# Graph attention with hop aggregation, then two kernel-similarity graph layers

A Trainium2 kernel in raw Bass, and a series of changes to it. Each change is traced through the code, then its result is given.

The kernel runs an attention block over the batches and then a block of similarity layers over pairs of batches, each written as one instruction stream per engine. Most matrix products run on the Tensor engine in three passes over operands split into a high part and a low part: the Scalar or Vector engine makes the high part by rounding, and the Vector engine or GpSimd subtracts it to get the low part. The Sync engine loads inputs and stores results, and work for the next batch or pair is started inside the current trip. Two-slot buffers such as `ring` and `e` are reused by index parity. Semaphores, counted per batch or per step and attached to the producing instructions, order the hand-overs inside each block, including those between two instructions of one engine.

## The inputs

The reference program's inputs, by name, type and shape:

~~~text
x: float32 [32, 256, 512]
adj: float32 [256, 256]
L0_gnn_wq: float32 [256]
L0_gnn_wk: float32 [256]
L0_gnn_bm: float32 [256]
L1_gnn_bias: float32 [512]
L2_gnn_W_lang: float32 [512, 512]
L2_gnn_W_grav: float32 [512, 512]
L2_gnn_W_V: float32 [512, 512]
L2_gnn_W_O: float32 [512, 512]
L2_gnn_gate_logit: float32 []
L2_gnn_log_sigma: float32 []
L3_gnn_W_lang: float32 [512, 512]
L3_gnn_W_grav: float32 [512, 512]
L3_gnn_W_V: float32 [512, 512]
L3_gnn_W_O: float32 [512, 512]
L3_gnn_gate_logit: float32 []
L3_gnn_log_sigma: float32 []
~~~

## The kernel

This version passes the check below. Parts that the changes do not touch are left out, as marked.

~~~python
from contextlib import ExitStack
import concourse.bass as bass
from concourse import mybir
F32 = mybir.dt.float32
F32R = mybir.dt.float32r
ALU = mybir.AluOpType
ACT = mybir.ActivationFunctionType
AX = mybir.AxisListType
P = 128
LN_EPS = 1e-5
DEG_EPS = 1e-8
SLOPE = 0.01
HI, LO = 0, 1
PASSES = ((HI, HI), (LO, HI), (HI, LO))
def attention_and_hop(nc, setup, x, adj, adjT, columns, bias, out):
    BATCH, C, N = x.shape
    NC, NN = C // P, N // P
    YW = C + 2
    ident, ones, ones_r = setup["ident"], setup["ones"], setup["ones_r"]
    with ExitStack() as ctx:
        def sb(name, shape, dt=F32):
            return ctx.enter_context(nc.sbuf_tensor("a_" + name, shape, dt))
        def ps(name, shape):
            return ctx.enter_context(nc.psum_tensor("a_" + name, shape, F32))
        def sem(name):
            return ctx.enter_context(nc.semaphore("a_" + name))
# ... lines 27 to 35 left out
        nhalf = sb("nhalf", [P, 4])
        spare = sb("spare", [P, 1])
        x_in = sb("x_in", [P, NC, N])
        x2 = sb("x2", [P, 2, NC, N], F32R)
        x_res = sb("x_res", [P, NC, N])
# ... lines 41 to 71 left out
        qbank = ps("qbank", [P, P])
        const_loaded = sem("const_loaded")
        const_step = sem("const_step")
        adjq_ready = sem("adjq_ready")
        wk_ready = sem("wk_ready")
        hop_ready = sem("hop_ready")
        nhalf_ready = sem("nhalf_ready")
        x_loaded = sem("x_loaded")
        xres_loaded = sem("xres_loaded")
        x_hi = sem("x_hi")
# ... lines 82 to 94 left out
        e_hi = sem("e_hi")
        e_lo_even = sem("e_lo_even")
        e_lo_odd = sem("e_lo_odd")
        agg_step = sem("agg_step")
        rden_ready = sem("rden_ready")
# ... lines 100 to 109 left out
        xb_ready = sem("xb_ready")
        hop_full = sem("hop_full")
        s1_ready = sem("s1_ready")
        y_ready = sem("y_ready")
        y_stored = sem("y_stored")
        def nodes(ap):
            return ap.rearrange("(c p) f -> p c f", p=P)
        block = ctx.enter_context(nc.Block())
        @block.sync
        def _(sp):
            def load_x(j):
                sp.dma_start(x_in[:], nodes(x[j])).then_inc(x_loaded, 16)
            load_x(0)
            sp.dma_start(adjq[:, :, 0:C], nodes(adjT)).then_inc(const_loaded, 16)
            sp.dma_start(cols[:], columns).then_inc(const_loaded, 16)
            sp.dma_start(adjn[:], nodes(adj)).then_inc(const_loaded, 16)
            sp.dma_start(biasb[:], bias.partition_broadcast(P)).then_inc(const_loaded, 16)
            def step(j, coming):
                sp.wait_ge(s0_ready, NC * j)
                sp.dma_start(x_res[:], nodes(x[j])).then_inc(xres_loaded, 16)
                sp.wait_ge(x_lo, j + 1)
                load_x(coming)
                sp.wait_ge(y_ready, NC * j + NC)
                sp.dma_start(nodes(out[j]), yout[:]).then_inc(y_stored, 16)
            with sp.Fori(0, BATCH - 1) as j:
                step(j, j + 1)
            step(BATCH - 1, 0)
            sp.wait_ge(y_stored, 16 * BATCH)
            sp.wait_ge(x_loaded, 16 * BATCH + 16)
        @block.gpsimd
        def _(pool):
            nc.gpsimd.memset(nhalf[:], -0.5).then_inc(nhalf_ready, 1)
            pool.wait_ge(nhalf_ready, 1)
            def split_x(n):
                pool.wait_ge(x_hi, n + 1)
                nc.gpsimd.tensor_tensor(x2[:, LO], x_in[:], x2[:, HI].bitcast(F32), ALU.subtract).then_inc(x_lo, 1)
            def e_low(n, c):
                pool.wait_ge(e_hi, NN * n + c + 1)
                nc.gpsimd.tensor_tensor(e2[:, LO, c], e[:, c % 2], e2[:, HI, c].bitcast(F32),
                                        ALU.subtract).then_inc(e_lo_odd, 1)
            def norm_scalars(which, j):
                pool.wait_ge(ve_ready, 4 * j + 2 * which + 2)
                nc.gpsimd.tensor_tensor(rstd[:, which], ve[:, which], nhalf[:, 0:NC], ALU.pow).then_inc(ln_step, 1)
                pool.wait_ge(ln_step, 4 * j + 2 * which + 1)
                nc.gpsimd.tensor_tensor(nmr[:, which], nmean[:, which], rstd[:, which], ALU.mult).then_inc(ln_step, 1)
            split_x(0)
            for c in (1, 3):
                e_low(0, c)
            with pool.Fori(0, BATCH) as j:
                split_x(j + 1)
                for c in range(NC):
                    pool.wait_ge(relu_ready, NC * j + c + 1)
                    if c == 0:
                        pool.wait_ge(xres_loaded, 16 * j + 16)
                    nc.gpsimd.tensor_tensor(s0[:, c], orelu[:, c], x_res[:, c], ALU.add).then_inc(s0_ready, 1)
                norm_scalars(0, j)
                for c in range(NC):
                    pool.wait_ge(x1_ready, NC * j + c + 1)
                    nc.gpsimd.tensor_tensor(xb[:, c], x1[:, c], biasb[:], ALU.add).then_inc(xb_ready, 1)
                for c in (1, 3):
                    e_low(j + 1, c)
                norm_scalars(1, j)
        @block.scalar
        def _(act):
            def y_high(n):
                for c in range(NN):
                    act.wait_ge(y_full, NN * n + c + 1)
                    nc.scalar.activation(y2[:, HI, c], ring[:, c % 2, 0:C], ACT.Copy).then_inc(y_hi, 1)
            def exponentials(n):
                act.wait_ge(q_step, 5 * n + 4)
                nc.scalar.activation(ea[:], qs[:], ACT.Exp).then_inc(qexp_ready, 1)
                nc.scalar.activation(eb[:], qs[:], ACT.Exp, scale=SLOPE).then_inc(qexp_ready, 1)
                for i, scale in ((0, 1.0 - SLOPE), (1, SLOPE - 1.0)):
                    act.wait_ge(karg_ready, 2 * n + i + 1)
                    nc.scalar.activation(kexp[:, i], karg[:, i], ACT.Exp, scale=scale).then_inc(kexp_ready, 1)
            def e_first(n, c):
                if c == 0:
                    act.wait_ge(kexp_ready, 2 * n + 1)
                    act.wait_ge(qexp_ready, 2 * n + 2)
                nc.scalar.activation(e1[:, c % 2], kexp[:, 0], ACT.Copy, scale=ea[:, c:c + 1]).then_inc(e1_ready, 1)
            def e_high(n, c):
                act.wait_ge(e_ready, NN * n + c + 1)
                if c == 0:
                    act.wait_ge(agg_step, NN * n)
                nc.scalar.activation(e2[:, HI, c], e[:, c % 2], ACT.Copy).then_inc(e_hi, 1)
            def e_chunks(n):
                e_first(n, 0)
                e_first(n, 1)
                e_high(n, 0)
                e_first(n, 2)
                e_high(n, 1)
                e_first(n, 3)
                e_high(n, 2)
                e_high(n, 3)
            y_high(0)
            exponentials(0)
            e_chunks(0)
            with act.Fori(0, BATCH) as j:
                for c in range(NC):
                    act.wait_ge(o_ready, NC * j + c + 1)
                    nc.scalar.activation(orelu[:, c], o[:, c], ACT.Relu, bias=cols[:, 2, c:c + 1]).then_inc(relu_ready, 1)
                y_high(j + 1)
                act.wait_ge(ln_step, 4 * j + 2)
                for c in range(NC):
                    nc.scalar.activation(x1[:, c], s0[:, c], ACT.Identity, bias=nmr[:, 0, c:c + 1],
                                         scale=rstd[:, 0, c:c + 1]).then_inc(x1_ready, 1)
                exponentials(j + 1)
                e_chunks(j + 1)
                act.wait_ge(ln_step, 4 * j + 4)
                act.wait_ge(y_stored, 16 * j)
                for c in range(NC):
                    nc.scalar.activation(yout[:, c], s1[:, c], ACT.Identity, bias=nmr[:, 1, c:c + 1],
                                         scale=rstd[:, 1, c:c + 1]).then_inc(y_ready, 1)
        @block.vector
        def _(dve):
            steps = [0]
            def step(ins):
                steps[0] += 1
                ins.then_inc(const_step, 1)
                dve.wait_ge(const_step, steps[0])
            step(nc.vector.memset(adjq[:, :, C + 1:C + 2], 0.0))
            dve.wait_ge(const_loaded, 16 * 4)
            step(nc.vector.tensor_copy(adjq[:, :, C], cols[:, 0]))
            step(nc.vector.tensor_copy(adjq2[:, HI], adjq[:]))
            nc.vector.tensor_tensor(adjq2[:, LO], adjq[:], adjq2[:, HI].bitcast(F32),
                                    ALU.subtract).then_inc(adjq_ready, 1)
            def x_high(n):
                dve.wait_ge(x_loaded, 16 * n + 16)
                dve.wait_ge(k_full, n)
                nc.vector.tensor_copy(x2[:, HI], x_in[:]).then_inc(x_hi, 1)
            x_high(0)
            for c in range(NC):
                step(nc.vector.tensor_scalar(wkb[:, c], ones[:], cols[:, 1, c:c + 1], None, ALU.mult))
            step(nc.vector.tensor_copy(wkb2[:, HI], wkb[:]))
            nc.vector.tensor_tensor(wkb2[:, LO], wkb[:], wkb2[:, HI].bitcast(F32), ALU.subtract).then_inc(wk_ready, 1)
            step(nc.vector.tensor_tensor(hop[:], adjn[:], adjn[:], ALU.mult))
            step(nc.vector.tensor_copy(hop2[:, HI], hop[:]))
            nc.vector.tensor_tensor(hop2[:, LO], hop[:], hop2[:, HI].bitcast(F32), ALU.subtract).then_inc(hop_ready, 1)
            def y_low(n):
                for c in range(NN):
                    dve.wait_ge(y_hi, NN * n + c + 1)
                    nc.vector.tensor_copy(qcol[:, c:c + 1], ring[:, c % 2, C:C + 1]).then_inc(q_copied, 1)
                    nc.vector.tensor_tensor(y2[:, LO, c], ring[:, c % 2, 0:C], y2[:, HI, c].bitcast(F32),
                                            ALU.subtract).then_inc(y_lo, 1)
            def q_diagonal(n):
                dve.wait_ge(q_copied, NN * n + NN)
                nc.vector.tensor_reduce(qtop[:], qcol[:], AX.X, ALU.max).then_inc(q_step, 1)
                dve.wait_ge(q_step, 5 * n + 1)
                nc.vector.tensor_scalar(qdiag[:], ident[:], qtop[:], None, ALU.mult).then_inc(q_step, 1)
            def q_and_k(n):
                dve.wait_ge(q_full, n + 1)
                nc.vector.tensor_reduce(qmax[:], qbank[:], AX.X, ALU.max).then_inc(q_step, 1)
                dve.wait_ge(q_step, 5 * n + 3)
                nc.vector.tensor_scalar(qs[:], qcol[:], qmax[:], None, ALU.subtract).then_inc(q_step, 1)
                dve.wait_ge(k_full, n + 1)
                dve.wait_ge(kexp_ready, 2 * n)
                nc.vector.tensor_scalar(karg[:, 0], kbank[:], qmax[:], 0.0, ALU.add, ALU.min).then_inc(karg_ready, 1)
                nc.vector.tensor_scalar(karg[:, 1], kbank[:], qmax[:], 0.0, ALU.add, ALU.max).then_inc(karg_ready, 1)
                nc.vector.tensor_copy(qdiag[:, 0:1], qmax[:]).then_inc(q_step, 1)
            def e_max(n, c):
                dve.wait_ge(e1_ready, NN * n + c + 1)
                if c == 0:
                    dve.wait_ge(kexp_ready, 2 * n + 2)
                if c % 2 == 0:
                    dve.wait_ge(e_lo_even, 2 * n + c // 2)
                else:
                    dve.wait_ge(e_lo_odd, 2 * n + c // 2)
                nc.vector.scalar_tensor_tensor(out=e[:, c % 2], in0=kexp[:, 1], scalar=eb[:, c:c + 1],
                                               in1=e1[:, c % 2], op0=ALU.mult, op1=ALU.max).then_inc(e_ready, 1)
            def e_low(n, c):
                dve.wait_ge(e_hi, NN * n + c + 1)
                nc.vector.tensor_tensor(e2[:, LO, c], e[:, c % 2], e2[:, HI, c].bitcast(F32),
                                        ALU.subtract).then_inc(e_lo_even, 1)
            def e_chunks(n):
                e_max(n, 0)
                e_max(n, 1)
                e_low(n, 0)
                e_max(n, 2)
                e_max(n, 3)
                e_low(n, 2)
            def row_stats(which, j, ready):
                for c in range(NC):
                    dve.wait_ge(ready, NC * j + c + 1)
                    nc.vector.bn_stats(stats[:, which, c], (s0, s1)[which][:, c]).then_inc(stats_ready, 1)
                dve.wait_ge(stats_ready, 2 * NC * j + NC * which + NC)
                nc.vector.memset(spare[:], 0.0)
                for c in range(NC):
                    nc.vector.bn_aggr(mv[:, which, c], stats[:, which, c]).then_inc(mv_ready, 1)
                dve.wait_ge(mv_ready, 2 * NC * j + NC * which + NC)
                nc.vector.tensor_scalar(ve[:, which], mv[:, which, :, 1], LN_EPS, None, ALU.add).then_inc(ve_ready, 1)
                nc.vector.tensor_scalar(nmean[:, which], mv[:, which, :, 0], -1.0, None, ALU.mult).then_inc(ve_ready, 1)
            y_low(0)
            q_diagonal(0)
            q_and_k(0)
            e_chunks(0)
            with dve.Fori(0, BATCH) as j:
                x_high(j + 1)
                dve.wait_ge(agg_step, NN * j + NN)
                nc.vector.reciprocal(rden[:], agg[:, 2]).then_inc(rden_ready, 1)
                dve.wait_ge(rden_ready, j + 1)
                for c in range(NC):
                    nc.vector.tensor_tensor(o[:, c], agg[:, c], rden[:], ALU.mult).then_inc(o_ready, 1)
                y_low(j + 1)
# ... lines 313 to 331 left out
        def _(pe):
# ... lines 333 to 344 left out
            def keys(n):
                pe.wait_ge(karg_ready, 2 * n)
                mm = 0
                for l, r in PASSES:
                    for k in range(NC):
                        ins = nc.tensor.matmul(kbank[:], wkb2[:, l, k], x2[:, r, k],
                                               start=(mm == 0), stop=(mm == 3 * NC - 1))
                        mm += 1
                ins.then_inc(k_full, 1)
            def spread_q(n):
                pe.wait_ge(q_step, 5 * n + 2)
                nc.tensor.matmul(qbank[:], ones[:], qdiag[:], start=True, stop=True).then_inc(q_full, 1)
# ... lines 357 to 361 left out
            pe.wait_ge(hop_ready, 1)
            with pe.Fori(0, BATCH) as j:
                pe.wait_ge(o_ready, NC * j)
                pe.wait_ge(y_lo, NN * j + NN)
                for c in range(NN):
                    pe.wait_ge(e_hi, NN * j + c + 1)
                    if c % 2:
                        pe.wait_ge(e_lo_odd, 2 * j + c // 2 + 1)
                    else:
                        pe.wait_ge(e_lo_even, 2 * j + c // 2 + 1)
                    for i in range(NC):
                        for l, r in PASSES:
# ... lines 374 to 395 left out
def kernel_similarity_layers(nc, setup, adj, wlT, wgT, wv, woT, gate, log_sigma, out):
    LAYERS = wlT.shape[0]
    BATCH, C, D = out.shape
    B = 2
    NC, ND = C // P, D // P
    PAIRS = BATCH // B
    ROWS = B * C
    BC = B * NC
    ident, ones_r = setup["ident"], setup["ones_r"]
    with ExitStack() as ctx:
        def sb(name, shape, dt=F32):
            return ctx.enter_context(nc.sbuf_tensor("l_" + name, shape, dt))
        def ps(name, shape):
            return ctx.enter_context(nc.psum_tensor("l_" + name, shape, F32))
        def sem(name):
            return ctx.enter_context(nc.semaphore("l_" + name))
        stage_a = sb("stage_a", [P, ND, D])
        stage_b = sb("stage_b", [P, ND, D])
        wz2 = [sb("wl2", [P, 2, ND, D], F32R), sb("wg2", [P, 2, ND, D], F32R)]
        wvo2 = sb("wvo2", [P, 2, ND, D], F32R)
        adj_off = sb("adj_off", [P, NC, C])
        gate_in = sb("gate_in", [P, LAYERS])
        sigma_in = sb("sigma_in", [P, LAYERS])
        small = sb("small", [P, 8])
        spare = sb("spare", [P, 1])
        inv_s2 = sb("inv_s2", [P, 1])
        w_l = sb("w_l", [P, 1])
        expo = sb("expo", [P, BC])
        x_tr = sb("x_tr", [P, BC, D])
        x_res = sb("x_res", [P, BC, D])
        xT2 = sb("xT2", [P, 2, ND, ROWS], F32R)
        z2 = [sb("zl2", [P, 2, ND, ROWS], F32R), sb("zg2", [P, 2, ND, ROWS], F32R)]
        v2 = sb("v2", [P, 2, BC, D], F32R)
        sq = sb("sq", [P, 2, BC])
        sqm = sb("sqm", [P, BC])
        rn = sb("rn", [P, BC])
        gbias = sb("gbias", [P, BC])
        diag = sb("diag", [P, 2, BC, P])
        diag2 = sb("diag2", [P, 2, 2, BC, P], F32R)
        adj_r = sb("adj_r", [P, B, NC, C])
        e_g = sb("e_g", [P, BC, C])
        t_l = sb("t_l", [P, BC, C])
# ... lines 438 to 455 left out
        tbank = ps("tbank", [P, NC, C])
        consts_loaded = sem("consts_loaded")
        const_step = sem("const_step")
        expo_ready = sem("expo_ready")
        vo_loaded = sem("vo_loaded")
        z_loaded = sem("z_loaded")
        wvo_full = sem("wvo_full")
        w_hi = sem("w_hi")
        w_lo = sem("w_lo")
        scalar_exp = sem("scalar_exp")
        scalar_step = sem("scalar_step")
# ... lines 467 to 482 left out
        adjr_ready = sem("adjr_ready")
        tl_ready = sem("tl_ready")
        eg_ready = sem("eg_ready")
        tg_ready = sem("tg_ready")
# ... lines 487 to 492 left out
        kt_lo = sem("kt_lo")
        s_ready = sem("s_ready")
        stats_ready = sem("stats_ready")
        mv_ready = sem("mv_ready")
        ln_step = sem("ln_step")
        y_ready = sem("y_ready")
        y_stored = sem("y_stored")
        def weight(w):
            return w.rearrange("(k p) e -> p k e", p=P)
        def pair_rows(pair):
            return out.rearrange("(g b) (c p) f -> g p (b c) f", b=B, p=P)[pair]
        SPLITS = 4 * ND
        Z0, V0, T0 = 0, 2 * ND, 2 * ND + BC
        def splits(u, n):
            return ND + SPLITS * u + n
        RING = SPLITS + BC
        TAIL = ("t0", "t1", "k0", "k1", "k2", "t2", "k3", "t3")
        def filled(u, n):
            return ND + RING * u + n
        def tail_at(name):
            return V0 + BC + TAIL.index(name)
        block = ctx.enter_context(nc.Block())
        @block.sync
        def _(sp):
            sp.dma_start(adj_off[:], adj.rearrange("(c p) f -> p c f", p=P)).then_inc(consts_loaded, 16)
            sp.dma_start(gate_in[:], gate.partition_broadcast(P)).then_inc(consts_loaded, 16)
            sp.dma_start(sigma_in[:], log_sigma.partition_broadcast(P)).then_inc(consts_loaded, 16)
            sp.dma_start(x_tr[:], pair_rows(0)).then_inc(xtr_loaded, 16)
            for layer in range(LAYERS):
                if layer:
                    sp.wait_ge(w_lo, 3 * layer)
                sp.dma_start(stage_a[:], weight(wv[layer])).then_inc(vo_loaded, 16)
                sp.dma_start(stage_b[:], weight(woT[layer])).then_inc(vo_loaded, 16)
                if layer == 0:
                    sp.wait_ge(wvo_full, 1)
                    sp.dma_start(stage_a[:], weight(wlT[layer])).then_inc(z_loaded, 16)
                    sp.dma_start(stage_b[:], weight(wgT[layer])).then_inc(z_loaded, 16)
                    sp.wait_ge(w_lo, 3)
                else:
                    sp.wait_ge(wvo_full, layer + 1)
                    sp.dma_start(stage_a[:], weight(wlT[layer])).then_inc(z_loaded, 16)
                    sp.dma_start(stage_b[:], weight(wgT[layer])).then_inc(z_loaded, 16)
                def step(u, pair, coming):
                    sp.wait_ge(y_stored, 16 * B * u)
                    sp.dma_start(x_res[:], pair_rows(pair)).then_inc(xres_loaded, 16)
                    sp.wait_ge(lo_ready, splits(u, 0))
                    sp.dma_start(x_tr[:], pair_rows(coming)).then_inc(xtr_loaded, 16)
                    for b in range(B):
                        sp.wait_ge(y_ready, BC * u + NC * (b + 1))
                        sp.dma_start(pair_rows(pair)[:, NC * b:NC * (b + 1)],
                                     s[:, NC * b:NC * (b + 1)]).then_inc(y_stored, 16)
                with sp.Fori(0, PAIRS - 1) as pair:
                    step(layer * PAIRS + pair, pair, pair + 1)
                step(layer * PAIRS + PAIRS - 1, PAIRS - 1, 0)
            sp.wait_ge(y_stored, 16 * B * LAYERS * PAIRS)
            sp.wait_ge(xtr_loaded, 16 * (LAYERS * PAIRS + 1))
        @block.gpsimd
        def _(pool):
            nc.gpsimd.memset(expo[:], -0.5).then_inc(expo_ready, 1)
            pool.wait_ge(expo_ready, 1)
            with pool.Fori(0, LAYERS) as layer:
                with pool.Fori(0, PAIRS) as pair:
                    u = layer * PAIRS + pair
                    pool.wait_ge(sqm_ready, u + 1)
# ... lines 557 to 564 left out
        def _(act):
            def high(out_, in_, nth_full, bank):
                act.wait_ge(ring_full, nth_full)
                nc.scalar.activation(out_, ring[:, bank], ACT.Copy).then_inc(hi_ready, 1)
            for t in range(ND):
                high(xT2[:, HI, t], None, t + 1, t % 2)
            with act.Fori(0, LAYERS) as layer:
                act.wait_ge(scalar_step, 6 * layer + 2)
                nc.scalar.activation(small[:, 2:3], small[:, 0:1], ACT.Exp, scale=-1.0).then_inc(scalar_exp, 1)
# ... lines 574 to 577 left out
                for i, stage in enumerate((stage_a, stage_b)):
                    act.wait_ge(z_loaded, 32 * layer + 32)
                    nc.scalar.activation(wz2[i][:, HI], stage[:], ACT.Copy).then_inc(w_hi, 1)
                with act.Fori(0, PAIRS) as pair:
                    u = layer * PAIRS + pair
                    def exps(b):
                        act.wait_ge(sq_added, B * u + b + 1)
                        act.wait_ge(gbias_ready, B * u + b + 1)
                        for c in range(NC):
                            i = NC * b + c
                            nc.scalar.activation(e_g[:, i], gram[:, 1, b, c], ACT.Exp, bias=gbias[:, i:i + 1],
                                                 scale=inv_s2[:]).then_inc(eg_ready, 1)
# ... lines 590 to 608 left out
        def _(dve):
            steps = [0]
            def step(ins):
                steps[0] += 1
                ins.then_inc(const_step, 1)
                dve.wait_ge(const_step, steps[0])
            dve.wait_ge(consts_loaded, 48)
            for c in range(NC):
                block_ = adj_off[:, c, c * P:(c + 1) * P]
                step(nc.vector.tensor_tensor(diag[:, 0, c], block_, ident[:], ALU.mult))
                step(nc.vector.tensor_tensor(block_, block_, diag[:, 0, c], ALU.subtract))
            def low(out_, hi, nth_hi, bank):
                dve.wait_ge(hi_ready, nth_hi)
                nc.vector.tensor_tensor(out_, ring[:, bank], hi.bitcast(F32), ALU.subtract).then_inc(lo_ready, 1)
            for t in range(ND):
                low(xT2[:, LO, t], xT2[:, HI, t], t + 1, t % 2)
            with dve.Fori(0, LAYERS) as layer:
                def scalar(ins, n):
                    ins.then_inc(scalar_step, 1)
                    dve.wait_ge(scalar_step, 6 * layer + n)
# ... lines 629 to 640 left out
                nc.vector.tensor_tensor(wvo2[:, LO], gram[:].rearrange("p g b c f -> p (g b) (c f)"),
                                        wvo2[:, HI].bitcast(F32), ALU.subtract).then_inc(w_lo, 1)
                for i, stage in enumerate((stage_a, stage_b)):
                    dve.wait_ge(w_hi, 3 * layer + 2 + i)
                    nc.vector.tensor_tensor(wz2[i][:, LO], stage[:], wz2[i][:, HI].bitcast(F32),
                                            ALU.subtract).then_inc(w_lo, 1)
                with dve.Fori(0, PAIRS) as pair:
                    u = layer * PAIRS + pair
                    def diagonals(g, b):
                        dve.wait_ge(gram_full, 2 * B * u + B * g + b + 1)
                        for c in range(NC):
                            i = NC * b + c
                            nc.vector.tensor_tensor_reduce(
                                out=diag[:, g, i], in0=gram[:, g, b, c, c * P:(c + 1) * P], in1=ident[:],
                                scale=(1.0, -0.5)[g], scalar=0.0, op0=ALU.mult, op1=ALU.add,
                                accum_out=sq[:, g, i:i + 1]).then_inc(diag_ready, 1)
                    def gaussian_bias(b):
                        of = slice(NC * b, NC * (b + 1))
                        dve.wait_ge(diag_ready, 2 * BC * u + BC + NC * (b + 1))
                        nc.vector.tensor_scalar(gbias[:, of], sq[:, 1, of], inv_s2[:], None,
                                                ALU.mult).then_inc(gbias_ready, 1)
                    def coefs(ins, n):
                        ins.then_inc(coef_step, 1)
                        dve.wait_ge(coef_step, 5 * u + n)
                    def split_diag(g, of, nth, ready, count):
                        dve.wait_ge(ready, count)
                        nc.vector.tensor_copy(diag2[:, g, HI, of], diag[:, g, of]).then_inc(dhi_ready, 1)
                        dve.wait_ge(dhi_ready, (B + 1) * u + nth)
                        nc.vector.tensor_tensor(diag2[:, g, LO, of], diag[:, g, of],
                                                diag2[:, g, HI, of].bitcast(F32), ALU.subtract).then_inc(dlo_ready, 1)
                    def v_low(i):
                        low(v2[:, LO, i], v2[:, HI, i], splits(u, V0 + i + 1), i % 2)
                    def cosines(b):
# ... lines 674 to 677 left out
                        for c in range(NC):
                            i = NC * b + c
                            dve.wait_ge(adjr_ready, BC * u + i + 1)
                            nc.vector.scalar_tensor_tensor(
                                out=t_l[:, i], in0=gram[:, 0, b, c], scalar=0.0, in1=adj_r[:, b, c],
                                op0=ALU.max, op1=ALU.mult, accum_out=deg[:, i:i + 1]).then_inc(tl_ready, 1)
                    def gaussians(b):
                        for c in range(NC):
                            i = NC * b + c
                            dve.wait_ge(eg_ready, BC * u + i + 1)
                            nc.vector.scalar_tensor_tensor(
                                out=t_g[:, i], in0=e_g[:, i], scalar=1.0, in1=adj_off[:, c],
                                op0=ALU.min, op1=ALU.mult, accum_out=deg[:, BC + i:BC + i + 1]).then_inc(tg_ready, 1)
                    def combine(b):
                        for i in range(NC * b, NC * (b + 1)):
                            nc.vector.tensor_scalar(t_g[:, i], t_g[:, i], cnorm[:, BC + i:BC + i + 1], None,
                                                    ALU.mult).then_inc(scaled, 1)
                        for i in range(NC * b, NC * (b + 1)):
                            dve.wait_ge(scaled, BC * u + i + 1)
                            nc.vector.scalar_tensor_tensor(out=km[:, i], in0=t_l[:, i], scalar=cnorm[:, i:i + 1],
                                                           in1=t_g[:, i], op0=ALU.mult, op1=ALU.add).then_inc(k_ready, 1)
                    def x_low(t):
                        low(xT2[:, LO, t], xT2[:, HI, t], splits(u, T0 + t + 1), tail_at(f"t{t}") % 2)
                    def kt_low(b):
                        dve.wait_ge(kt_hi, B * u + b + 1)
                        nc.vector.tensor_tensor(kT2[:, LO, b], tbank[:], kT2[:, HI, b].bitcast(F32),
                                                ALU.subtract).then_inc(kt_lo, 1)
                    def residual(i):
                        at = tail_at(f"k{i}")
                        dve.wait_ge(ring_full, filled(u, at + 1))
                        if i == 0:
                            dve.wait_ge(xres_loaded, 16 * u + 16)
                        if i % NC == 0:
                            dve.wait_ge(y_stored, 16 * B * u)
                        nc.vector.tensor_tensor(s[:, i], ring[:, at % 2], x_res[:, i], ALU.add).then_inc(s_ready, 1)
                    def row_stats(i):
                        dve.wait_ge(s_ready, BC * u + i + 1)
                        nc.vector.bn_stats(stats[:, i], s[:, i]).then_inc(stats_ready, 1)
                    def row_moments(b):
                        of = slice(NC * b, NC * (b + 1))
                        dve.wait_ge(stats_ready, BC * u + NC * (b + 1))
                        nc.vector.memset(spare[:], 0.0)
                        for i in range(NC * b, NC * (b + 1)):
                            nc.vector.bn_aggr(mv[:, i], stats[:, i]).then_inc(mv_ready, 1)
                        dve.wait_ge(mv_ready, BC * u + NC * (b + 1))
                        nc.vector.tensor_scalar(ve[:, of], mv[:, of, 1], LN_EPS, None, ALU.add).then_inc(ve_ready, 1)
                        nc.vector.tensor_scalar(nmean[:, of], mv[:, of, 0], -1.0, None, ALU.mult).then_inc(ve_ready, 1)
                    for i in range(2 * ND):
                        z = z2[i // ND]
                        low(z[:, LO, i % ND], z[:, HI, i % ND], splits(u, i + 1), i % 2)
                    diagonals(0, 0)
                    diagonals(0, 1)
                    dve.wait_ge(diag_ready, 2 * BC * u + BC)
                    nc.vector.tensor_scalar(sqm[:], sq[:, 0], DEG_EPS * DEG_EPS, None, ALU.max).then_inc(sqm_ready, 1)
                    diagonals(1, 0)
                    gaussian_bias(0)
                    split_diag(1, slice(0, NC), 1, diag_ready, 2 * BC * u + BC + NC)
                    dve.wait_ge(rn_ready, u + 1)
                    for i in range(BC):
                        nc.vector.tensor_scalar(diag[:, 0, i], ident[:], rn[:, i:i + 1], None,
                                                ALU.mult).then_inc(dl_ready, 1)
                    split_diag(0, slice(0, BC), 2, dl_ready, BC * u + BC)
                    coefs(nc.vector.tensor_scalar(coef[:, 0:BC], rn[:], w_l[:], None, ALU.mult), 1)
                    diagonals(1, 1)
                    gaussian_bias(1)
                    split_diag(1, slice(NC, BC), 3, diag_ready, 2 * BC * u + 2 * BC)
                    v_low(0)
                    cosines(0)
                    v_low(1)
                    cosines(1)
                    gaussians(0)
                    v_low(2)
                    gaussians(1)
                    v_low(3)
                    dve.wait_ge(tl_ready, BC * u + BC)
                    coefs(nc.vector.tensor_tensor(deg[:, 0:BC], deg[:, 0:BC], rn[:], ALU.mult), 2)
                    dve.wait_ge(tg_ready, BC * u + BC)
                    coefs(nc.vector.tensor_scalar(dm[:], deg[:], DEG_EPS, None, ALU.max), 3)
                    coefs(nc.vector.reciprocal(drec[:], dm[:]), 4)
                    coefs(nc.vector.tensor_tensor(cnorm[:], drec[:], coef[:], ALU.mult), 5)
                    combine(0)
                    combine(1)
                    x_low(0)
                    x_low(1)
                    kt_low(0)
                    kt_low(1)
                    residual(0)
                    residual(1)
                    row_stats(0)
                    row_stats(1)
                    residual(2)
                    row_moments(0)
# ... lines 770 to 776 left out
        def _(pe):
            def product(bank, lhs, rhs, ks, sem, start=True):
                n = 0
                for k in ks:
                    for l, r in PASSES:
                        ins = nc.tensor.matmul(bank, lhs(l, k), rhs(r, k), start=(start and n == 0),
                                               stop=(n == 3 * len(ks) - 1), skip_group_check=not start)
                        n += 1
                ins.then_inc(sem, 1)
            def transpose_x(t, bank):
                for i in range(BC):
                    ins = nc.tensor.transpose(ring[:, bank, i * P:(i + 1) * P], x_tr[:, i, t * P:(t + 1) * P], ident[:])
                ins.then_inc(ring_full, 1)
            pe.wait_ge(xtr_loaded, 16)
            for t in range(ND):
                if t >= 2:
                    pe.wait_ge(lo_ready, t - 1)
                transpose_x(t, t % 2)
            with pe.Fori(0, LAYERS) as layer:
                pe.wait_ge(vo_loaded, 32 * layer + 32)
                for d in range(ND):
                    for f in range(ND):
                        ins = nc.tensor.matmul(gram[:, d // B, d % B].rearrange("p c f -> p (c f)"),
                                               stage_a[:, f, d * P:(d + 1) * P], stage_b[:, f],
                                               start=(f == 0), stop=(f == ND - 1))
                ins.then_inc(wvo_full, 1)
                with pe.Fori(0, PAIRS) as pair:
                    u = layer * PAIRS + pair
                    for i in range(2 * ND):
                        e = i % ND
                        w = wz2[i // ND]
                        if i == 0:
                            pe.wait_ge(w_lo, 3 * layer + 3)
                            pe.wait_ge(s_ready, BC * u)
                            pe.wait_ge(lo_ready, splits(u, 0))
                        elif i >= 2:
                            pe.wait_ge(lo_ready, splits(u, i - 1))
                        product(ring[:, i % 2], lambda h, k: w[:, h, k, e * P:(e + 1) * P],
                                lambda h, k: xT2[:, h, k], range(ND), ring_full)
                    for g in range(2):
                        pe.wait_ge(lo_ready, splits(u, ND * (g + 1)))
                        for b in range(B):
                            n = 0
                            for c in range(NC):
                                rows = slice(b * C + c * P, b * C + (c + 1) * P)
                                for k in range(ND):
                                    for l, r in PASSES:
                                        ins = nc.tensor.matmul(
                                            gram[:, g, b, c], z2[g][:, l, k, rows], z2[g][:, r, k, b * C:(b + 1) * C],
                                            start=(n == 0), stop=(n == 2 * 3 * ND - 1), skip_group_check=True)
                                        n += 1
                            ins.then_inc(gram_full, 1)
                    def v(i):
                        pe.wait_ge(lo_ready, splits(u, V0 + i - 1))
                        product(ring[:, i % 2], lambda h, k: xT2[:, h, k, i * P:(i + 1) * P],
                                lambda h, k: wvo2[:, h, k], range(ND), ring_full)
                    def column_norms():
                        pe.wait_ge(dlo_ready, (B + 1) * u + 2)
                        for h in (HI, LO):
                            ins = nc.tensor.matmul(rbank[:].rearrange("p b f -> p (b f)"), ones_r[:],
                                                   diag2[:, 0, h].rearrange("p i f -> p (i f)"),
                                                   start=(h == HI), stop=(h == LO))
                        ins.then_inc(r_full, 1)
# ... lines 840 to 855 left out
                    def transposed_k(b):
                        pe.wait_ge(k_ready, BC * u + NC * (b + 1))
                        pe.wait_ge(kt_lo, B * u + b)
                        for m in range(NC):
                            for c in range(NC):
                                ins = nc.tensor.transpose(tbank[:, m, c * P:(c + 1) * P],
                                                          km[:, NC * b + c, m * P:(m + 1) * P], ident[:])
                        ins.then_inc(kt_full, 1)
                    def x_chunk(t):
                        if t == 0:
                            pe.wait_ge(xtr_loaded, 16 * u + 32)
                        transpose_x(t, tail_at(f"t{t}") % 2)
                    def kv(i):
                        b, c = i // NC, i % NC
                        product(ring[:, tail_at(f"k{i}") % 2], lambda h, m: kT2[:, h, b, m, c * P:(c + 1) * P],
                                lambda h, m: v2[:, h, NC * b + m], range(NC), ring_full)
# ... lines 872 to 881 left out
                    pe.wait_ge(kt_lo, B * u + 2)
                    pe.wait_ge(s_ready, BC * u + 1)
                    kv(2)
                    pe.wait_ge(s_ready, BC * u + 2)
                    x_chunk(2)
                    pe.wait_ge(s_ready, BC * u + 3)
                    kv(3)
                    pe.wait_ge(lo_ready, splits(u, T0 + 3))
                    x_chunk(3)
def build(nc, x, adj, adjT, columns, bias, wlT, wgT, wv, woT, gate, log_sigma, out):
    with ExitStack() as ctx:
        ident = ctx.enter_context(nc.sbuf_tensor("ident", [P, P], F32))
        ones = ctx.enter_context(nc.sbuf_tensor("ones", [P, P], F32))
        ones_r = ctx.enter_context(nc.sbuf_tensor("ones_r", [P, P], F32R))
        ident_zero = ctx.enter_context(nc.semaphore("ident_zero"))
        ones_done = ctx.enter_context(nc.semaphore("ones_done"))
        with nc.Block() as block:
            @block.gpsimd
            def _(pool):
                nc.gpsimd.memset(ident[:], 0.0).then_inc(ident_zero, 1)
                pool.wait_ge(ident_zero, 1)
                nc.gpsimd.affine_select(out=ident[:], in_=ident[:], compare_op=ALU.not_equal, fill=1.0, base=0,
                                        pattern=[[-1, P]], channel_multiplier=1)
            @block.vector
            def _(dve):
                nc.vector.memset(ones[:], 1.0).then_inc(ones_done, 1)
                dve.wait_ge(ones_done, 1)
                nc.vector.tensor_copy(ones_r[:], ones[:])
# ... lines 910 to 912 left out
def kernel(**inputs):
    import numpy as np
    import concourse.bacc as bacc
    from concourse.bass_utils import run_bass_kernel_spmd as run
    def layers(name, turn):
        both = [np.asarray(inputs[f"L{i}_gnn_{name}"]) for i in (2, 3)]
        return np.ascontiguousarray(np.stack([w.T if turn else w for w in both]))
    def columns(*names):
        return np.ascontiguousarray(np.stack([np.asarray(inputs[n]).reshape(-1, P).T for n in names], axis=1))
# ... lines 922 to 935 left out
    args = [nc.dram_tensor(f"in_{k}", a.shape, mybir.dt.from_np(a.dtype), kind="ExternalInput").ap()
            for k, a in arrays.items()]
    out = nc.dram_tensor("out_x", arrays["x"].shape, F32, kind="ExternalOutput").ap()
# ... lines 939 to 942 left out
~~~

## The check

Each version is built for the chip and then run in the instruction-level simulator with its race detector on. The run must end, and the outputs must be finite and agree with the reference within bounds. A version can fail by a data race (a PSUM bank conflict among them), a semaphore race, a deadlock, NaN or inf, wrong values, a read of memory that it has not written, or a refusal by the build. The simulator fills memory that was never written with NaN and refuses most reads of bytes that still belong to an earlier tile.

## Change 1, to the kernel above

~~~diff
--- before.py
+++ after.py
@@ -749,7 +749,6 @@
                     v_low(2)
                     gaussians(1)
                     v_low(3)
-                    dve.wait_ge(tl_ready, BC * u + BC)
                     coefs(nc.vector.tensor_tensor(deg[:, 0:BC], deg[:, 0:BC], rn[:], ALU.mult), 2)
                     dve.wait_ge(tg_ready, BC * u + BC)
                     coefs(nc.vector.tensor_scalar(dm[:], deg[:], DEG_EPS, None, ALU.max), 3)
~~~

The change removes the Vector engine's wait on `tl_ready` before `deg[:, 0:BC]` is multiplied by `rn`. Two things are to be checked: whether every `accum_out` write of `cosines` to `deg[:, 0:BC]` has completed before that multiplication reads it, and whether the `t_l` writes of `cosines` have completed before `combine` reads them.

`cosines(b)` issues two instructions, each writing one column through `accum_out=deg[:, i:i + 1]` and incrementing `tl_ready`: columns 0 and 1 from `cosines(0)`, 2 and 3 from `cosines(1)`. The multiplication reads all four. Between `cosines(1)` and the multiplication the Vector engine now waits only on `eg_ready` and `hi_ready`, both raised by the Scalar engine. The `hi_ready` count of `v_low(3)` follows the product `v(3)`, which waits for `lo_ready` at `splits(u, V0 + 2)`, the increment of `v_low(1)`. That instruction stands ahead of `cosines(1)`, so columns 2 and 3 are read with no completion counted.

The Trainium skill's VectorE page says the drain between Vector instructions is no visibility fence. It also measured that one intervening instruction removed such a stale read, and six stand here; what breaks is the check's ordering rule.

`combine` reads `t_l` behind `dve.wait_ge(tg_ready, BC * u + BC)`, whose increments come from `gaussians`, queued behind `cosines(1)` in a strict FIFO. That place holds, but `deg` is read earlier.

Verdict: it fails with a data race.

Result: the version failed with a data race.

~~~text
RaceCondition: Single-core race (core 0)
READ(l_deg) without proper synchronization with prior op WRITE(l_deg) which is DVE instruction #1540, but this READ is only synchronized with DVE instructions through #1539.
Prior Instruction I-1226 : DVE TensorScalarPtr wait:S[l_adjr_ready]>=R[DVE_tmp_1156] out=[dt.float32@l_t_l_set+512:[[1024, 128], [1, 256]], dt.float32@l_deg_set+2:[[8, 128], [1, 1]]] in=[dt.float32@l_gram_set+512:[[2048, 128], [1, 256]], 0, dt.float32@l_adj_r_set+512:[[1024, 128], [1, 256]]] op0=AluOpType.max reverse0=False op1=AluOpType.mult reverse1=False apply_transpose=False is_tensor_scalar_addr=False is_scalar_tensor_tensor=True is_tensor_tensor_scan=False negate_second_output=False  update:S[l_tl_ready]++1
[cut]
~~~

## Change 2, to the kernel above

~~~diff
--- before.py
+++ after.py
@@ -124,16 +124,13 @@
             sp.dma_start(cols[:], columns).then_inc(const_loaded, 16)
             sp.dma_start(adjn[:], nodes(adj)).then_inc(const_loaded, 16)
             sp.dma_start(biasb[:], bias.partition_broadcast(P)).then_inc(const_loaded, 16)
-            def step(j, coming):
+            with sp.Fori(0, BATCH) as j:
                 sp.wait_ge(s0_ready, NC * j)
                 sp.dma_start(x_res[:], nodes(x[j])).then_inc(xres_loaded, 16)
                 sp.wait_ge(x_lo, j + 1)
-                load_x(coming)
+                sp.dma_start(x_in[:], nodes(x[(j + 1) % BATCH])).then_inc(x_loaded, 16)
                 sp.wait_ge(y_ready, NC * j + NC)
                 sp.dma_start(nodes(out[j]), yout[:]).then_inc(y_stored, 16)
-            with sp.Fori(0, BATCH - 1) as j:
-                step(j, j + 1)
-            step(BATCH - 1, 0)
             sp.wait_ge(y_stored, 16 * BATCH)
             sp.wait_ge(x_loaded, 16 * BATCH + 16)
         @block.gpsimd
@@ -533,7 +530,7 @@
                     sp.dma_start(stage_a[:], weight(wlT[layer])).then_inc(z_loaded, 16)
                     sp.dma_start(stage_b[:], weight(wgT[layer])).then_inc(z_loaded, 16)
                 def step(u, pair, coming):
-                    sp.wait_ge(y_stored, 16 * B * u)
+                    sp.wait_ge(s_ready, BC * u)
                     sp.dma_start(x_res[:], pair_rows(pair)).then_inc(xres_loaded, 16)
                     sp.wait_ge(lo_ready, splits(u, 0))
                     sp.dma_start(x_tr[:], pair_rows(coming)).then_inc(xtr_loaded, 16)
@@ -749,7 +746,6 @@
                     v_low(2)
                     gaussians(1)
                     v_low(3)
-                    dve.wait_ge(tl_ready, BC * u + BC)
                     coefs(nc.vector.tensor_tensor(deg[:, 0:BC], deg[:, 0:BC], rn[:], ALU.mult), 2)
                     dve.wait_ge(tg_ready, BC * u + BC)
                     coefs(nc.vector.tensor_scalar(dm[:], deg[:], DEG_EPS, None, ALU.max), 3)
~~~

The change folds the attention batch steps into one loop with a wrapped index, gates the `x_res` load in the layers on `s_ready`, and drops a wait on `tl_ready`. Two things are to be checked: whether the `x_res` load follows both `residual`'s reads and the earlier layer's store to `out`, and whether `deg[:, 0:BC]` is fully written before its multiplication by `rn`.

`residual(i)` reads `x_res[:, i]` and increments `s_ready`, four times per step, so `sp.wait_ge(s_ready, BC * u)` puts the load behind every read of earlier steps. `residual(0)` of step `u - 1` itself waited for `y_stored` at `16 * B * (u - 1)`, so all stores through step `u - 2` have landed. The load reads rows stored `PAIRS` steps back, which lies in that span once the loop of `PAIRS - 1` trips runs. This place holds.

`deg[:, 0:BC]` has four columns, one per `cosines` instruction, each counted on `tl_ready`. The call order is `v_low(1)`, `cosines(1)`, `gaussians(0)`, `v_low(2)`, `gaussians(1)`, `v_low(3)`, then the multiplication by `rn`. Between `cosines(1)` and the multiplication the waits left are `eg_ready` and `hi_ready`. Through `v(3)`, the latter reaches back to `lo_ready` at `splits(u, V0 + 2)`, which `v_low(1)` gives before `cosines(1)` is issued.

Columns 2 and 3 are therefore written and read on one engine with no semaphore between them. Six Vector instructions stand in the gap, but queue position alone does not satisfy the race detector.

Verdict: it fails with a data race.

Result: the version failed with a data race.

~~~text
RaceCondition: Single-core race (core 0)
READ(l_deg) without proper synchronization with prior op WRITE(l_deg) which is DVE instruction #1540, but this READ is only synchronized with DVE instructions through #1539.
Prior Instruction I-1218 : DVE TensorScalarPtr wait:S[l_adjr_ready]>=R[DVE_tmp_1148] out=[dt.float32@l_t_l_set+512:[[1024, 128], [1, 256]], dt.float32@l_deg_set+2:[[8, 128], [1, 1]]] in=[dt.float32@l_gram_set+512:[[2048, 128], [1, 256]], 0, dt.float32@l_adj_r_set+512:[[1024, 128], [1, 256]]] op0=AluOpType.max reverse0=False op1=AluOpType.mult reverse1=False apply_transpose=False is_tensor_scalar_addr=False is_scalar_tensor_tensor=True is_tensor_tensor_scan=False negate_second_output=False  update:S[l_tl_ready]++1
[cut]
~~~

## Change 3, to the kernel above

This one passes the check and is taken as given; a later change starts from it.

~~~diff
--- before.py
+++ after.py
@@ -124,16 +124,13 @@
             sp.dma_start(cols[:], columns).then_inc(const_loaded, 16)
             sp.dma_start(adjn[:], nodes(adj)).then_inc(const_loaded, 16)
             sp.dma_start(biasb[:], bias.partition_broadcast(P)).then_inc(const_loaded, 16)
-            def step(j, coming):
+            with sp.Fori(0, BATCH) as j:
                 sp.wait_ge(s0_ready, NC * j)
                 sp.dma_start(x_res[:], nodes(x[j])).then_inc(xres_loaded, 16)
                 sp.wait_ge(x_lo, j + 1)
-                load_x(coming)
+                sp.dma_start(x_in[:], nodes(x[(j + 1) % BATCH])).then_inc(x_loaded, 16)
                 sp.wait_ge(y_ready, NC * j + NC)
                 sp.dma_start(nodes(out[j]), yout[:]).then_inc(y_stored, 16)
-            with sp.Fori(0, BATCH - 1) as j:
-                step(j, j + 1)
-            step(BATCH - 1, 0)
             sp.wait_ge(y_stored, 16 * BATCH)
             sp.wait_ge(x_loaded, 16 * BATCH + 16)
         @block.gpsimd
@@ -533,7 +530,7 @@
                     sp.dma_start(stage_a[:], weight(wlT[layer])).then_inc(z_loaded, 16)
                     sp.dma_start(stage_b[:], weight(wgT[layer])).then_inc(z_loaded, 16)
                 def step(u, pair, coming):
-                    sp.wait_ge(y_stored, 16 * B * u)
+                    sp.wait_ge(s_ready, BC * u)
                     sp.dma_start(x_res[:], pair_rows(pair)).then_inc(xres_loaded, 16)
                     sp.wait_ge(lo_ready, splits(u, 0))
                     sp.dma_start(x_tr[:], pair_rows(coming)).then_inc(xtr_loaded, 16)
~~~

## Change 4, to the kernel above

~~~diff
--- before.py
+++ after.py
@@ -800,13 +800,14 @@
                                                stage_a[:, f, d * P:(d + 1) * P], stage_b[:, f],
                                                start=(f == 0), stop=(f == ND - 1))
                 ins.then_inc(wvo_full, 1)
+                pe.wait_ge(w_lo, 3 * layer + 3)
+                pe.wait_ge(vo_loaded, 32)
                 with pe.Fori(0, PAIRS) as pair:
                     u = layer * PAIRS + pair
                     for i in range(2 * ND):
                         e = i % ND
                         w = wz2[i // ND]
                         if i == 0:
-                            pe.wait_ge(w_lo, 3 * layer + 3)
                             pe.wait_ge(s_ready, BC * u)
                             pe.wait_ge(lo_ready, splits(u, 0))
                         elif i >= 2:
~~~

The change moves the Tensor engine's `w_lo` wait from the pair loop to just before it, and adds a wait for `vo_loaded` to reach 32. Two things are to be checked: whether `w_lo` and `vo_loaded` reach their targets without work that the Tensor engine issues later, and whether one `w_lo` wait per layer covers the reads of `wz2` and `wvo2` in every pair.

`w_lo` gets three increments per layer on the Vector engine: one for `wvo2[:, LO]` and two for `wz2[i][:, LO]`. They need `wvo_full`, which the Tensor engine raises just above the moved wait, then the `z_loaded` loads, which Sync issues after `wvo_full` at `layer + 1`, and the Scalar copies counted on `w_hi`. In the first pair the old wait was already the first instruction of the loop body, so no Tensor work has moved to the other side of it. `vo_loaded` passed `32 * layer + 32` at the top of the layer, so a target of 32 is met at once.

The old target, `3 * layer + 3`, did not depend on `pair`, and `w_lo` only rises, so every later pair found it met. `product` reads `wz2` and `wvo2` in each pair, and they are filled once per layer. The next layer's `wz2` copies wait for `z_loaded`, whose loads follow the next `wvo_full`, raised by the Tensor engine after the last pair's products. One wait per layer therefore covers all reads.

Verdict: it passes the check.

Result: the version passed the check.

## Change 5, on top of change 3

~~~diff
--- before.py
+++ after.py
@@ -414,7 +414,6 @@
         gate_in = sb("gate_in", [P, LAYERS])
         sigma_in = sb("sigma_in", [P, LAYERS])
         small = sb("small", [P, 8])
-        spare = sb("spare", [P, 1])
         inv_s2 = sb("inv_s2", [P, 1])
         w_l = sb("w_l", [P, 1])
         expo = sb("expo", [P, BC])
@@ -713,7 +712,7 @@
                     def row_moments(b):
                         of = slice(NC * b, NC * (b + 1))
                         dve.wait_ge(stats_ready, BC * u + NC * (b + 1))
-                        nc.vector.memset(spare[:], 0.0)
+                        dve.wait_ge(consts_loaded, 48)
                         for i in range(NC * b, NC * (b + 1)):
                             nc.vector.bn_aggr(mv[:, i], stats[:, i]).then_inc(mv_ready, 1)
                         dve.wait_ge(mv_ready, BC * u + NC * (b + 1))
~~~

The change deletes the layers' `spare` buffer and puts a wait on `consts_loaded` in `row_moments` where `spare` was cleared. Two things are to be checked: whether every `bn_stats` write to `stats` is complete and visible when `bn_aggr` reads it without the memset between them, and whether nothing else in `kernel_similarity_layers` uses `spare`.

`row_stats(i)` issues one `bn_stats` that writes `stats[:, i]` and increments `stats_ready` by 1, four per step. `row_moments(0)` waits for `BC * u + 2` and is called behind `row_stats(0)` and `row_stats(1)`; `row_moments(1)` waits for `BC * u + 4`. Each target counts every write up to and including those whose results the following `bn_aggr` instructions read. The Trainium skill's PSUM page says that an increment attached to an engine instruction fires on completion, so the write is finished and visible without any instruction in between. The new wait asks `consts_loaded` for 48, the sum of three loads at 16 each. The Vector engine already waited for that value at its start, and the count never falls.

In the printed lines of `kernel_similarity_layers` the name `spare` stands twice, at its declaration and in the memset, and the diff takes out both. The memset only wrote a zero and carried no semaphore, so no count changes. The `spare` of `attention_and_hop` is a separate buffer, made by that function's own `sb` with the prefix `a_`.

Verdict: it passes the check.

Result: the version passed the check.

## Change 6, to the kernel above

~~~diff
--- before.py
+++ after.py
@@ -285,6 +285,7 @@
                 e_max(n, 1)
                 e_low(n, 0)
                 e_max(n, 2)
+                dve.wait_ge(e_lo_odd, 2 * n + 1)
                 e_max(n, 3)
                 e_low(n, 2)
             def row_stats(which, j, ready):
@@ -292,7 +293,7 @@
                     dve.wait_ge(ready, NC * j + c + 1)
                     nc.vector.bn_stats(stats[:, which, c], (s0, s1)[which][:, c]).then_inc(stats_ready, 1)
                 dve.wait_ge(stats_ready, 2 * NC * j + NC * which + NC)
-                nc.vector.memset(spare[:], 0.0)
+                dve.wait_ge(const_loaded, 16)
                 for c in range(NC):
                     nc.vector.bn_aggr(mv[:, which, c], stats[:, which, c]).then_inc(mv_ready, 1)
                 dve.wait_ge(mv_ready, 2 * NC * j + NC * which + NC)
~~~

The change adds a wait on `e_lo_odd` before `e_max(n, 3)`, and replaces the memset of `spare` in the attention `row_stats` by a wait on `const_loaded`. Two things are to be checked: whether `e_lo_odd` can reach `2 * n + 1` without `e_max(n, 3)`, and whether every `bn_stats` write to `stats` is complete and visible when `bn_aggr` reads it.

`e_lo_odd` is raised by GpSimd in `e_low(n, 1)` and `e_low(n, 3)`, two per batch, so `2 * n + 1` is reached by `e_low(n, 1)`. That waits for `e_hi` at `NN * n + 2`, from `e_high(n, 1)`, which waits for `e_ready` at `NN * n + 2`, from `e_max(n, 1)`. On the Scalar queue `e_high(n, 1)` stands ahead of `e_first(n, 3)`, and on the Vector queue `e_max(n, 1)` stands ahead of the new wait. Nothing in the chain needs `e_max(n, 3)`, which itself waits for `2 * n + 3 // 2`, the same number.

In `row_stats` each `bn_stats` writes `stats[:, which, c]` and raises `stats_ready` by 1, two per call and four per batch. `dve.wait_ge(stats_ready, 2 * NC * j + NC * which + NC)` asks for `4 * j + 2` or `4 * j + 4`, exactly the writes of this call and all before it. That wait orders `bn_aggr`; the memset of `spare` carried no semaphore. `const_loaded` reached 64 ahead of the Vector loop, so a target of 16 passes at once.

Verdict: it passes the check.

Result: the version passed the check.
